# A change to a kernel

A Trainium2 kernel in raw Bass. Each change is traced through the code before it is run; then its result is given, and at the end why.

## The kernel

This version passes the check below. Parts that the changes do not touch are left out, as marked.

~~~python
from contextlib import ExitStack
import concourse.bass as bass
from concourse import mybir
P = 128
N = 2500
NT = -(-N // P)
NP = NT * P
BT = 4
BLK = BT * P
NB = NP // BLK
D = 256
DK = D // P
# ... lines 13 to 18 left out
TP = 4
NG = -(-E // (P * TP))
# ... lines 21 to 29 left out
E0 = 6
# ... lines 31 to 40 left out
N_WEIGHTS0 = 3 * E0 + 3
# ... lines 42 to 47 left out
COLS = {"bias0": 2, "rb1": 1, "eb1": 2 * E0, "eb2": 2 * E0, "ln1_g": 2, "ln1_b": 2, "ln2_g": 2, "ln2_b": 2,
        "bo": 2, "gb1": FK, "mb1": 2 * E1}
ROWS = {"rb2": E0, "qkvb": 3 * D, "b2": D, "alpha": 1, "beta": 1, "comp": NREL * NBASE}
# ... lines 51 to 72 left out
def windows(nc, engine, g, i, first=0):
# ... lines 74 to 79 left out
class Mem:
# ... lines 81 to 86 left out
    def cleared_sem(self, name):
        self.cleared.append(self.nc.alloc_semaphore(name=f"{self.prefix}_{name}"))
        return self.cleared[-1]
# ... lines 90 to 93 left out
def load_x(sp, d, g, b):
    sp.dma_start(g.x[:, b * BT:(b + 1) * BT, :],
                 d.x[b * BLK:(b + 1) * BLK, :].rearrange("(t p) c -> p t c", p=P)).then_inc(g.x_loaded[b], 16)
def stage_load(nc, d, g):
    with ExitStack() as ctx:
# ... lines 99 to 105 left out
        psC = m.ps("psC", [P, 512])
        loaded, line_loaded, chain = m.cleared_sem("loaded"), m.cleared_sem("line_loaded"), m.cleared_sem("chain")
        diag_ready, downs_ready, counted = m.cleared_sem("diag_ready"), m.cleared_sem("downs_ready"), m.cleared_sem("counted")
        with nc.Block() as block:
# ... lines 110 to 126 left out
            def _(dve):
# ... lines 128 to 138 left out
                t.mark(nc.vector.tensor_copy(count[:, :], psC[0:1, 0:1]))
# ... lines 140 to 143 left out
            def _(pe):
                pe.wait_ge(downs_ready, 1)
                nc.tensor.matmul(psC[0:1, 0:1], downs[:, :], ones[:, :], start=True, stop=True).then_inc(counted, 1)
        m.clear()
        nc.all_engine_barrier()
def stage_sort(nc, d, g):
    RN = 512
    with ExitStack() as ctx:
# ... lines 152 to 169 left out
        psD = m.ps("psD", [P, 512])
        shapes_ready, chain, zeroed = m.cleared_sem("shapes_ready"), m.cleared_sem("chain"), m.cleared_sem("zeroed")
        wide_ready, spread, seen, counted = m.cleared_sem("wide_ready"), m.cleared_sem("spread"), m.cleared_sem("seen"), m.cleared_sem("counted")
        ef_got, rec_ready, scattered = m.cleared_sem("ef_got"), m.cleared_sem("rec_ready"), m.cleared_sem("scattered")
        chain2, chain3, back, turned, efT_ready, stored = (m.cleared_sem(n) for n in
                                                           ("chain2", "chain3", "back", "turned", "efT_ready", "stored"))
        with nc.Block() as block:
# ... lines 177 to 189 left out
            def _(sp):
                with sp.If(sp.value_load(g.flags[0:1, 0:1], min_val=0, max_val=1)):
                    sp.wait_ge(zeroed, 1)
# ... lines 193 to 209 left out
            def _(dve):
                with dve.If(dve.value_load(g.flags[0:1, 0:1], min_val=0, max_val=1)):
                    nc.vector.memset(onesb[:, :], 1.0)
                    nc.vector.memset(rec[:, :], 0.0).then_inc(zeroed, 1)
# ... lines 214 to 216 left out
                    nc.vector.tensor_scalar(junk[:, 0:P], below[:, :], 0.0, None, ALU.is_gt).then_inc(zeroed, 1)
                    dve.wait_ge(zeroed, 2)
                    nc.vector.tensor_copy(below[:, :], junk[:, 0:P])
                    nc.vector.tensor_copy(dstF[:, :], g.dstI[:, :]).then_inc(zeroed, 1)
                    dve.wait_ge(zeroed, 3)
                    with dve.Fori(0, ET) as i:
# ... lines 223 to 232 left out
                        t.mark(nc.vector.scalar_tensor_tensor(out=same[:, :], in0=psD[:, 0:P], scalar=col[:, 0:1], in1=below[:, :],
# ... lines 234 to 264 left out
                    with dve.Fori(0, ET) as i:
                        dve.wait_ge(back, i * 16 + 16)
                        for c, to in enumerate((g.srcI, g.dstI, g.typI, g.ew)):
                            nc.vector.tensor_copy(to[:, ds(i, 1)], rec[:, c:c + 1])
                        dve.wait_ge(turned, i + 1)
                        nc.vector.tensor_copy(efT[:, :], psD[0:ED, 0:P]).then_inc(efT_ready, 1)
# ... lines 271 to 273 left out
            def _(pe):
                with pe.If(pe.value_load(g.flags[0:1, 0:1], min_val=0, max_val=1)):
                    pe.wait_ge(zeroed, 1)
                    with pe.Fori(0, ET) as i:
                        pe.wait_ge(wide_ready, i + 1)
                        nc.tensor.matmul(psD[:, 0:P], wide[:, :], g.ident[:, :], start=True, stop=True).then_inc(spread, 1)
# ... lines 280 to 284 left out
                    with pe.Fori(0, ET) as i:
                        pe.wait_ge(back, i * 16 + 16)
                        nc.tensor.transpose(psD[:, 0:P], rec[:, 4:4 + P], g.ident[:, :]).then_inc(turned, 1)
# ... lines 288 to 298 left out
SG = 16
SGG = SG // TP
NSG = ET // SG
LAG = SGG + 3
SLOTS = NG + LAG
VW = DH + 1
FAR = 1.5e38
INS = 2
RINGC = 9
BC = 2
CB = BC * P
NC = NP // CB
# ... lines 311 to 316 stand in the diff
    with ExitStack() as ctx:
        m = Mem(nc, ctx, "tab")
        xn = m.sb("xn", [P, 2, BT, D])
        xT = m.sb("xT", [P, 2, DK, BLK])
        stat = m.sb("stat", [P, BT, 6])
        mv = m.sb("mv", [P, 2, BT, 2])
        std = m.sb("std", [P, BT])
# ... lines 324 to 345 left out
        pidx = m.sb("pidx", [P, 1])
        tidx = m.sb("tidx", [P, ET])
        xt = m.sb("xt", [P, 8])
        winx = m.sb("winx", [P, XS])
        h_stored = [m.cleared_sem(f"h_stored{b}") for b in range(3)]
        psT = m.ps("psT", [P, DK, BLK])
        psH = m.ps("psH", [P, 4, 512])
# ... lines 353 to 362 stand in the diff
            t, j = divmod(c, CPT)
            if j in ACT_CH:
                eng.wait_ge(h_took_act, t * 2 + ACT_CH.index(j) + 1)
            elif j in DVE_CH:
                eng.wait_ge(h_took_dve, t * 2 + DVE_CH.index(j) + 1)
            else:
                eng.wait_ge(looped, t + 1)
        with nc.Block() as block:
            @block.gpsimd
            def _(pool):
# ... lines 373 to 382 left out
                nc.gpsimd.memset(zero[:, :], 0.0).then_inc(zero_ready, 1)
                pool.wait_ge(bias_ready, 1)
                for b in range(NB):
                    pool.wait_ge(xn_ready, b + 1)
                    xb = g.x[:, b * BT:(b + 1) * BT, :]
                    nc.gpsimd.tensor_tensor(xb, xb, biasR[:, :].unsqueeze(1).to_broadcast([P, BT, D]), ALU.add).then_inc(biased, 1)
            @block.vector
            def _(dve):
                t = Tally(ch)
                n = Tally(norm_chain)
                w = Tally(wr_chain)
                def norm(b):
                    dve.wait_ge(g.x_loaded[b], 16)
# ... lines 396 to 411 left out
                def relation(r):
                    wr = Wr[:, :, r * D:(r + 1) * D]
                    dve.wait_ge(wr_first, r + 1)
# ... lines 415 to 422 left out
                def take(tile, j):
                    c = tile * CPT + j
                    dve.wait_ge(h_made, c + 1)
                    if j == NCH:
                        dve.wait_ge(biased, tile // BT + 1)
                        nc.vector.tensor_tensor(g.x[:, tile, :], psH[:, c % 4, 0:D], g.x[:, tile, :], ALU.add).then_inc(looped, 1)
# ... lines 429 to 444 left out
                ins.then_inc(biasB_ready, 1)
# ... lines 446 to 448 left out
                dve.wait_ge(bias_made, 1)
                nc.vector.tensor_copy(biasR[:, :], psI[:, 1, 0:D]).then_inc(bias_ready, 1)
# ... lines 451 to 529 left out
                for tile in range(3, NT):
                    for j in (0, 2, 4):
                        take(tile, j)
                    if tile % BT == 1 and tile // BT + 1 < NB and tile >= BT:
# ... lines 534 to 543 left out
            def _(act):
# ... lines 545 to 562 left out
                for r in range(NREL):
                    c = ROW["comp"][0] + r * NBASE
                    nc.scalar.activation(Wr[:, :, r * D:(r + 1) * D], g.basis[:, 0, :, :], ACT.Identity,
                                         scale=g.rows[:, c:c + 1]).then_inc(wr_first, 1)
                    if r == 0:
                        take_turned(0)
                for tile in range(NT):
# ... lines 570 to 572 left out
                    if tile % BT == 1 and b + 1 < NB:
                        norm(b + 1)
                    if tile % BT == 2 and b + 1 < NB:
                        take_turned(b + 1)
            @block.tensor
            def _(pe):
# ... lines 579 to 606 left out
                pe.wait_ge(biasB_ready, 1)
# ... lines 608 to 610 left out
                ins.then_inc(bias_made, 1)
                pe.wait_ge(g.basis_loaded, 32)
                for tile in range(NT):
                    tile_sums(tile)
                    if tile == 2:
                        pe.wait_ge(extra_ready, 1)
                        nc.tensor.matmul(psI[:, 0, 0:P], pick0[:, :], g.ident[:, :], start=True, stop=True)
                        nc.tensor.matmul(psI[:, 0, P:2 * P], pickl[:, :], g.ident[:, :], start=True, stop=True).then_inc(extra_turned, 1)
                    if tile % BT == 2 and tile // BT + 1 < NB:
# ... lines 620 to 625 stand in the diff
                sp.dma_start(d.agg[0:NP, :].rearrange("(t p) c -> p t c", p=P),
                             zero[:, 0:D].unsqueeze(1).to_broadcast([P, NT, D])).then_inc(zeroed, 16)
                sp.dma_start(d.agg[NP:AGGR, :], zero[0:WG, 0:D]).then_inc(zeroed, 16)
# ... lines 629 to 639 stand in the diff
        m.clear()
        nc.all_engine_barrier()
def index_copies(nc, act, g, ixs, got, copied, i, slots=range(G)):
    for b in slots:
        act.wait_ge(got[b], i * 16 + 16)
        settle(act)
        nc.scalar.copy(ixs[:, b:b + 1], g.srcI[:, ds(i * G + (G + b), 1)]).then_inc(copied, 1)
# ... lines 647 to 663 left out
def stage_all_windows0(nc, d, g):
    with ExitStack() as ctx:
# ... lines 666 to 671 left out
        psG = m.ps("psG", [P, 512])
        copied, got, oh_ready, summed, part_ready, stored, zero_ready, zeroed = (m.cleared_sem(n) for n in (
            "copied", "got", "oh_ready", "summed", "part_ready", "stored", "zero_ready", "zeroed"))
        with nc.Block() as block:
            @block.scalar
            def _(act):
                with act.If(act.value_load(g.over[0:1, 0:1], min_val=0, max_val=2 * NP)):
                    nc.scalar.copy(ixs[:, :], g.idx0[:, 0:1]).then_inc(copied, 1)
                    with act.Fori(0, KS) as i:
                        act.wait_ge(summed, i + 1)
                        nc.scalar.copy(part[:, :], psG[0:W, 0:D]).then_inc(part_ready, 1)
# ... lines 683 to 686 left out
            def _(pool):
                with pool.If(pool.value_load(g.over[0:1, 0:1], min_val=0, max_val=2 * NP)):
                    nc.gpsimd.memset(zero[:, :], 0.0).then_inc(zero_ready, 1)
                    pool.wait_ge(zeroed, 32)
# ... lines 691 to 701 left out
            def _(sp):
                with sp.If(sp.value_load(g.over[0:1, 0:1], min_val=0, max_val=2 * NP)):
                    sp.wait_ge(zero_ready, 1)
                    sp.dma_start(d.agg[0:NP, :].rearrange("(t p) c -> p t c", p=P),
                                 zero[:, :].unsqueeze(1).to_broadcast([P, NT, D])).then_inc(zeroed, 16)
                    sp.dma_start(d.agg[NP:AGGR, :], zero[0:WG, :]).then_inc(zeroed, 16)
                    sp.wait_ge(zeroed, 32)
# ... lines 709 to 717 left out
            def _(pe):
                with pe.If(pe.value_load(g.over[0:1, 0:1], min_val=0, max_val=2 * NP)):
                    with pe.Fori(0, KS) as i:
                        pe.wait_ge(oh_ready, i + 1)
                        pe.wait_ge(got, i * 16 + 16)
                        nc.tensor.matmul(psG[0:W, 0:D], oh[:, :], hg[:, :], start=True, stop=True).then_inc(summed, 1)
# ... lines 724 to 775 left out
def blocks_order0():
    out = [("norm", 0, 0), ("turn", 0, 0)]
    for b in range(NB):
        out += [(what, b + by, e) for what, by, e in ORDER0 if 0 <= b + by < NB]
    last = NB - 1
    return out + [("post", last, 0), ("turn2", last, 0)] + [("q", last, n) for n in range(BT)] + [("rest", last, 0), ("low", last, 0)]
def order0(pace):
    out, todo, spent = [], list(range(NG)), 0.0
    for what, b, e in blocks_order0():
        if what == "norm":
            while todo and todo[0] <= READY_AFTER[b] + 1:
# ... lines 787 to 794 left out
def stage_sums_experts(nc, d, g, redo):
    with ExitStack() as ctx:
        p = "re0" if redo else "ex0"
        m = Mem(nc, ctx, p)
        if not redo:
# ... lines 800 to 820 left out
        r.p, r.m, r.k, r.gate, r.gateT = (m.sb("r_p", [P, BT, E0]), m.sb("r_m", [P, BT, 4]), m.sb("r_k", [P, 2, BT, E0]),
                                          m.sb("gate", [P, BT, E0]), m.sb("gateT", [E0, BLK]))
        r.shifted, r.p_ready = m.cleared_sem("shifted"), m.cleared_sem("p_ready")
        xn = m.sb("xn", [P, BT, D])
        xn2 = m.sb("xn2", [P, BT, D])
        xT = m.sb("xT", [P, DK, BLK])
        x2T = m.sb("x2T", [P, DK, BLK])
        rhT = m.sb("rhT", [P, BLK])
        h1 = m.sb("h1", [P, 2, DK, BLK])
        h2 = m.sb("h2", [P, 2, DK, BLK])
        acc = m.sb("acc", [P, BT, D])
        qkv = m.sb("qkv", [P, BT, 3 * D])
        q3 = m.sb("q3", [P, BT, 3, D], BF16)
        rest = xn2
        psG = m.ps("psG", [P, 512])
# ... lines 836 to 849 stand in the diff
                 "high_ready", "rest_ready", "mid_ready", "q3_ready", "kv_stored", "q3_stored", "later")
# ... lines 851 to 857 stand in the diff
         s.high_ready, s.rest_ready, s.mid_ready, s.q3_ready, s.kv_stored, s.q3_stored, s.later) = (m.cleared_sem(n) for n in names)
        CH = [min(P, TP * NG - c * P) for c in range(-(-TP * NG // P))]
        LAST = NB - 1
        order = blocks_order0() if redo else order0(5.6)
        half = {}
        for what, b, e in order:
            if what in ("A", "B"):
                for o in range(DK):
                    half[what, b, e, o] = len(half)
# ... lines 867 to 873 stand in the diff
                    program(eng)
            else:
                program(eng)
        with nc.Block() as block:
            @block.gpsimd
            def _(pool):
                if not redo:
# ... lines 881 to 888 left out
            def _(dve):
# ... lines 890 to 900 left out
                def take_nodes(n):
# ... lines 902 to 904 left out
                    nc.vector.tensor_copy(dT[:, n % 2, :], psM[:, n % 2 * P:n % 2 * P + P]).then_inc(s.dT_ready, 1)
                def borders(n):
                    dve.wait_ge(s.dT_ready, n + 1)
# ... lines 908 to 914 left out
                    dve.wait_ge(s.ne_ready, n + 1)
                    nc.vector.tensor_scalar(mk[:, n % 4, 1:P], ne[:, n % 2, 0:P - 1], -FAR, None, ALU.mult).then_inc(s.cut_ready, 1)
                def spots(i):
                    dve.wait_ge(db_got[i % 2], 16 * (i // 2 + 1))
                    if i >= 2:
                        dve.wait_ge(ohT_stored[i % 2], 16 * (i // 2))
                    nc.vector.tensor_scalar(ohT[:, i % 2, :], db[:, i % 2, :], g.qnode[:, 0:1], None, ALU.is_equal).then_inc(s.ohT_ready, 1)
# ... lines 922 to 928 stand in the diff
                        for n in pair(i - 1):
                            part_of(n)
                def moments(x, st, v, t, var_ready):
                    t.wait(dve)
                    for q in range(BT):
                        ins = nc.vector.bn_stats(st[:, q, :], x(q))
                    t.mark(ins)
# ... lines 936 to 939 left out
                def scaled(x, out, v, sd, rs, t):
                    t.mark(nc.vector.reciprocal(rs[:, :], sd[:, :]))
                    t.wait(dve)
                    for q in range(BT):
                        ins = nc.vector.tensor_scalar(out(q), x(q), v[:, q, 0:1], rs[:, q:q + 1], ALU.subtract, ALU.mult)
                    return ins
# ... lines 946 to 952 stand in the diff
                    t.mark(nc.vector.tensor_tensor(xb, xb, g.u[:, b * BT:(b + 1) * BT, :], ALU.add))
                    moments(lambda q: g.x[:, b * BT + q, :], stat, mv, t, s.var_ready)
                    dve.wait_ge(s.std_ready, b + 1)
                    scaled(lambda q: g.x[:, b * BT + q, :], lambda q: xn[:, q, :], mv, std, rstd, t).then_inc(s.xn_ready, 1)
                    t.close()
                def gates(b):
                    t = Tally(s.gate_chain, b, 20)
                    dve.wait_ge(s.logits, b + 1)
                    if b >= 1:
                        dve.wait_ge(s.c_used, b * E0 * BT)
                        dve.wait_ge(s.gate_turned, b)
                    gates_dve(nc, dve, g, r, t, b, E0, psW[:, 1, 0:BT * E0].rearrange("p (t e) -> p t e", t=BT), row(g, "rb2"), 2)
# ... lines 965 to 972 left out
                    mix_dve(nc, dve, r, t, E0, r.m[:, :, 0], r.m[:, :, 1], s.gate_ready)
                    dve.wait_ge(s.gate_ready, b + 1)
                    t.close()
                def add_x(b):
                    dve.wait_ge(s.c_used, (b + 1) * E0 * BT)
# ... lines 978 to 992 left out
                def add_biases(b):
# ... lines 994 to 996 left out
                    nc.vector.tensor_tensor(ub, ub, g.ab[:, :].unsqueeze(1).to_broadcast([P, BT, D]), ALU.add).then_inc(s.biased, 1)
                def sum_expert(b, e):
                    if e == 0:
                        dve.wait_ge(s.acc_ready, b + 1)
                    for q in range(BT):
                        n = (b * E0 + e) * BT + q
# ... lines 1003 to 1006 left out
                        nc.vector.scalar_tensor_tensor(out=acc[:, q, :], in0=psC[:, q, :], scalar=r.gate[:, q, e:e + 1],
# ... lines 1008 to 1025 left out
                def program(_):
                    if not redo:
# ... lines 1028 to 1036 left out
                        nc.vector.tensor_scalar(g.ab[:, :], psM[:, 0:D], row(g, "alpha"), None, ALU.mult).then_inc(s.ab_ready, 1)
                        dve.wait_ge(s.grp_turned, 1)
                        nc.vector.tensor_copy(g.qnode[:, :], psD[0:WQ, 384:385])
                        for c, n in enumerate(CH):
                            ins = nc.vector.tensor_copy(dT16[0:n, c, :], psD[0:n, c * P:(c + 1) * P])
# ... lines 1042 to 1068 left out
            def _(act):
# ... lines 1070 to 1077 left out
                def program(_):
                    for what, b, e in order:
                        if what == "group":
# ... lines 1081 to 1083 left out
                            nc.scalar.copy(part[:, b % SUMS, :], psG[0:WG, 0:D]).then_inc(s.part_ready, 1)
# ... lines 1085 to 1106 left out
                        if what == "mix":
                            act.wait_ge(s.gate_turned, b + 1)
                            nc.scalar.copy(r.gateT[:, :], psC[0:E0, 0:2, :].rearrange("p a c -> p (a c)")).then_inc(s.gateT_ready, 1)
# ... lines 1110 to 1132 left out
            def _(pe):
                def turn_nodes(n):
                    pe.wait_ge(s.rep_ready, n + 1)
                    pe.wait_ge(s.ab_ready, 1)
                    if n >= 2:
                        pe.wait_ge(s.dT_ready, n // 2 * 2)
                    nc.tensor.transpose(psM[:, n % 2 * P:n % 2 * P + P], rep[:, n % 2, :, :].rearrange("p t a -> p (t a)"), g.ident[:, :]).then_inc(s.rep_turned, 1)
                def group(i):
# ... lines 1141 to 1143 left out
                    for t in tiles(i):
                        last = t == tiles(i)[-1]
                        if last and i >= 1:
                            nc.tensor.matmul(psG[0:1, 0:D], g.follow[0:WG, i - 1:i], part[:, (i - 1) % SUMS, :], start=False, stop=False)
                        pe.wait_ge(got[t % RING0], 16 * (t // RING0 + 1))
                        ins = nc.tensor.matmul(psG[0:WG, 0:D], oh[:, i % 3, t % TP, :], hg[:, t % RING0, :], start=(t % TP == 0), stop=last)
# ... lines 1150 to 1152 left out
                def layer(what, b, e):
                    w, x = (g.w1, xT) if what == "A" else (g.w2, h1[:, e % 2, :, :])
# ... lines 1155 to 1163 left out
                def output(b, e):
                    pe.wait_ge(s.half_ready, half["B", b, e, 1] + 1)
                    for q in range(BT):
                        n = (b * E0 + e) * BT + q
                        if q % 2 == 0:
                            if e == 0:
                                pe.wait_ge(s.gateT_ready, b + 1)
                            else:
                                pe.wait_ge(s.c_used, n - BT + 2)
                        for k in range(DK):
                            ins = nc.tensor.matmul(psC[:, q, :], h2[:, e % 2, k, q * P:(q + 1) * P], g.w3[:, e, k, :],
                                                   start=(k == 0), stop=(k == DK - 1))
# ... lines 1176 to 1181 stand in the diff
                        pe.wait_ge(s.qkv_ready, b * BT + n)
                    elif n >= 2:
                        pe.wait_ge(s.qkv_ready, b * BT + n - 1)
                    for o, (a, c) in enumerate(((0, 512), (512, 768))):
                        for k in range(DK):
                            ins = nc.tensor.matmul(bank[:, o, 0:c - a], x2T[:, k, n * P:(n + 1) * P], g.wqkv[:, k, a:c],
                                                   start=(k == 0), stop=(k == DK - 1))
                    ins.then_inc(s.qkv_made, 1)
                def mix(b):
                    pe.wait_ge(s.gate_ready, b + 1)
# ... lines 1192 to 1198 stand in the diff
                                                  r.gate[:, q, :], g.ident[:, :])
                    ins.then_inc(s.gate_turned, 1)
                    pe.wait_ge(s.gateT_ready, b + 1)
                    for q in range(BT):
                        ins = nc.tensor.matmul(psW[:, q // 2, (q % 2) * D:(q % 2 + 1) * D], r.gateT[:, q * P:(q + 1) * P],
                                               g.b3[:, :], start=True, stop=True)
                    ins.then_inc(s.bias_mixed, 1)
                def program(_):
                    if not redo:
                        pe.wait_ge(s.boB_ready, 1)
                        for k in range(DK):
                            ins = nc.tensor.matmul(psM[:, k * P:(k + 1) * P], boB[:, k, :], g.ident[:, :], start=True, stop=True)
                        ins.then_inc(s.bo_made, 1)
                        pe.wait_ge(s.qrow_ready, 1)
                        nc.tensor.matmul(psD[0:WQ, 384:385], qrow[0:1, :], g.ident[0:1, 0:1], start=True, stop=True)
                        for c, n in enumerate(CH):
                            ins = nc.tensor.transpose(psD[0:n, c * P:(c + 1) * P], g.dstgrp[:, c * P:c * P + n], g.ident[:, :])
                        ins.then_inc(s.grp_turned, 1)
                    for what, b, e in order:
                        if what == "group":
                            group(b)
                        if what == "turn":
# ... lines 1221 to 1227 stand in the diff
                                pe.wait_ge(s.qkv_ready, (b - 1) * BT)
                            turn(nc, g, psW, lambda q: xn[:, q, :]).then_inc(s.turned, 1)
                        if what == "hidden":
                            pe.wait_ge(s.xT_ready, b + 1)
                            for k in range(DK):
                                ins = nc.tensor.matmul(psW[:, 0, :], g.rw1[:, k, :], xT[:, k, :], start=(k == 0), stop=(k == DK - 1))
                            ins.then_inc(s.hidden, 1)
                        if what in ("A", "B"):
                            layer(what, b, e)
                        if what == "logits":
                            pe.wait_ge(s.rhT_ready, b + 1)
                            for q in range(BT):
                                ins = nc.tensor.matmul(psW[:, 1, q * E0:(q + 1) * E0], rhT[:, q * P:(q + 1) * P], g.rw2[:, :],
# ... lines 1241 to 1246 left out
                        if what == "turn2":
                            pe.wait_ge(s.xn2_ready, b + 1)
                            pe.wait_ge(s.acc_ready, min(b + 2, NB))
# ... lines 1250 to 1256 left out
            def _(sp):
# ... lines 1258 to 1260 left out
                def load_nodes(i):
                    if i >= 2:
                        sp.wait_ge(s.ohT_ready, i - 1)
                    sp.dma_start(db[:, i % 2, :], d.dstT[0:1, i * TP * P:(i + 1) * TP * P].to_broadcast([WQ, TP * P])).then_inc(db_got[i % 2], 16)
                def keep_spots(i):
                    sp.wait_ge(s.ohT_ready, i + 1)
                    sp.dma_start(d.ohT[i * WQ:(i + 1) * WQ, :], ohT[:, i % 2, :]).then_inc(ohT_stored[i % 2], 16)
                def keep_masks(n):
                    sp.wait_ge(s.cut_ready, n + 1)
                    sp.dma_start(d.masks[n * P:(n + 1) * P, :], mk[:, n % 4, :]).then_inc(mk_stored[n % 4], 16)
                def load_sums(b):
# ... lines 1272 to 1286 stand in the diff
                def program(_):
                    if redo:
                        for b in range(NB):
                            sp.dma_start(g.x[:, b * BT:(b + 1) * BT, :],
                                         d.x1[b * BLK:(b + 1) * BLK, :].rearrange("(t p) c -> p t c", p=P)).then_inc(s.x_loaded, 16)
                            load_sums(b)
                        sp.wait_ge(s.sums_loaded, 16 * NB)
                    else:
# ... lines 1295 to 1300 left out
                        for i in range(2):
                            load_nodes(i)
                    for what, b, e in order:
                        if what == "group":
                            at = sp.value_load(g.win[0:1, b * TP:b * TP + 1], min_val=0, max_val=NP)
                            sp.wait_ge(s.part_ready, b + 1)
                            if b >= 1:
                                sp.wait_ge(s.stored, 16 * b)
                            sp.dma_start(d.agg[ds(at, WG), :], part[:, b % SUMS, :]).then_inc(s.stored, 16)
                            if b in READY_AFTER:
                                sp.wait_ge(s.stored, 16 * (b + 1))
                                load_sums(READY_AFTER.index(b))
# ... lines 1313 to 1321 stand in the diff
                        if what == "q" and e == BT - 1:
                            sp.wait_ge(s.qkv_ready, (b + 1) * BT)
                            if b >= 1:
                                sp.wait_ge(s.kv_stored, 16 * b)
                            sp.dma_start(d.kv[b * BLK:(b + 1) * BLK, :].rearrange("(t p) c -> p t c", p=P), qkv[:, :, D:3 * D]).then_inc(s.kv_stored, 16)
                        if what == "rest":
                            sp.wait_ge(s.biased, b + 1)
                            for v, to in ((g.x, d.x2), (g.u, d.u2)):
                                sp.dma_start(to[b * BLK:(b + 1) * BLK, :].rearrange("(t p) c -> p t c", p=P), v[:, b * BT:(b + 1) * BT, :]).then_inc(s.xu_stored, 16)
                        if what == "low":
# ... lines 1332 to 1334 left out
                            sp.dma_start(d.q3[b * (3 * BLK):(b + 1) * (3 * BLK), :].rearrange("(t p s) c -> p t s c", p=P, s=3),
                                         q3[:, :, :, :]).then_inc(s.q3_stored, 16)
                    sp.wait_ge(s.kv_stored, 16 * NB)
                    sp.wait_ge(s.q3_stored, 16 * NB)
                    sp.wait_ge(s.xu_stored, 32 * NB)
                    if not redo:
                        sp.wait_ge(s.stored, 16 * NG)
                        for sems, n in ((oh_stored, NG), (ohT_stored, NG), (mk_stored, NSG)):
# ... lines 1343 to 1358 stand in the diff
N_LOADED1 = 5
SEGMENTS = (
    (("att", 0),),
    (("wo", 0),),
    (("turnN", 0), ("f", 0), ("f", 1), ("y", 0), ("f", 2), ("y", 1)),
    (("f", 3), ("y", 2), ("f", 4), ("y", 3), ("f", 5), ("y", 4)),
    (("f", 6), ("y", 5), ("f", 7), ("y", 6), ("y", 7), ("norm", 0)),
# ... lines 1366 to 1385 left out
def stage_attention(nc, d, g, redo):
    with ExitStack() as ctx:
        m = Mem(nc, ctx, "rea" if redo else "att")
        if not redo:
# ... lines 1390 to 1396 left out
            S = m.sb("S", [P, 2, SG, H])
# ... lines 1398 to 1428 left out
        r.shifted, r.p_ready = m.cleared_sem("shifted"), m.cleared_sem("rp_ready")
# ... lines 1430 to 1432 left out
        psG = m.ps("psG", [P, 512])
        psR = m.ps("psR", [P, 3, 512])
        kv_got = [] if redo else [m.cleared_sem(f"kv_got{b}") for b in range(RINGC)]
        in_got = [m.cleared_sem(f"in_got{b}") for b in range(INS)]
        oh_got = [m.cleared_sem(f"oh_got{b}") for b in range(3)]
        mk_got = [m.cleared_sem(f"mk_got{b}") for b in range(2)]
        blk_got = [m.cleared_sem(f"blk_got{b}") for b in range(2)]
        names = ("filled", "ones_ready", "q_ready", "ep_made", "ep_ready", "added", "product", "reduced", "s_ready", "turned", "scanned", "m_ready",
# ... lines 1441 to 1447 left out
        (s.filled, s.ones_ready, s.q_ready, s.ep_made, s.ep_ready, s.added, s.product, s.reduced, s.s_ready, s.turned, s.scanned, s.m_ready,
# ... lines 1449 to 1453 left out
         s.a1_made, s.h1_ready, s.c_ready, s.c_used, s.out_ready, s.out_stored) = (m.cleared_sem(n) for n in names)
        psF, psL = psT[0:1, 0:P], psT[0:1, P:2 * P]
        psCol, psCarry = psT[:, P:P + 2], psT[0:1, P + 4:P + 4 + H * VW]
        order = order1(0 if redo else SLOTS)
        assert redo or all(e > DONE_AFTER[b] for what, b, e in order if what == "load")
        bank, before, last, turn_of = {}, {}, {}, 0
        for what, b, e in order:
            for unit in {"att": ("turnA",), "wo": ("wo",), "turnN": ("turnN",), "f": ("f",), "turnX": ("turnX",), "A": ("A",),
# ... lines 1462 to 1464 left out
                elif unit == "f":
# ... lines 1466 to 1478 left out
        def softmax(i, step):
            n = i // SGG - 1
            return n if i % SGG == step and 0 <= n < NSG else None
        def guarded(eng, program):
            if redo:
# ... lines 1484 to 1486 left out
                program(eng)
        with nc.Block() as block:
            @block.gpsimd
            def _(pool):
                if not redo:
                    for t in range(TE):
# ... lines 1493 to 1498 stand in the diff
            def _(dve):
                def heads(i):
                    return S[:, i // SGG % 2, i % SGG * TP:(i % SGG + 1) * TP, :]
                def keys(i):
                    return kv[:, i % RINGC * TP:i % RINGC * TP + TP, H:H + D]
                def add(i):
# ... lines 1505 to 1507 left out
                    nc.vector.tensor_tensor(k, k, epb[:, i % 2, :, :].unsqueeze(2).to_broadcast([P, TP, H, DH]), ALU.add).then_inc(s.added, 1)
                def multiply(i):
                    dve.wait_ge(s.added, i + 1)
# ... lines 1511 to 1701 left out
                def program(_):
                    if not redo:
# ... lines 1704 to 1728 left out
            def _(act):
                def slot_first(i):
# ... lines 1731 to 1742 left out
                    if 0 <= j < NG:
# ... lines 1744 to 1746 left out
                        nc.scalar.copy(part[:, j % 3, :], psG[0:WG, 0:H * VW]).then_inc(s.part_ready, 1)
                def features(i):
                    act.wait_ge(s.ep_made, i + 1)
                    if i >= 2:
                        act.wait_ge(s.added, i - 1)
# ... lines 1752 to 1761 left out
                def program(_):
                    if not redo:
# ... lines 1764 to 1805 left out
            def _(pe):
# ... lines 1807 to 1820 left out
                def sums(i):
# ... lines 1822 to 1826 left out
                    out = psG[:, 0:H * VW]
# ... lines 1828 to 1878 left out
                def program(_):
                    if not redo:
# ... lines 1881 to 1967 left out
            def _(sp):
# ... lines 1969 to 1990 left out
                def load_weights(i):
# ... lines 1992 to 1995 left out
                    if 4 + FK <= i < 4 + FK + E1:
                        e = i - 4 - FK
                        for w_sb, w in ((g.mw1, d.mw1), (g.mw2, d.mw2)):
                            sp.dma_start(w_sb[:, e, :, :], w[e].rearrange("(k p) o -> p k o", p=P)).then_inc(g.weights1, 16)
                def steps(features):
                    if not redo:
# ... lines 2002 to 2007 left out
                    for what, b, e in order:
                        j = b - LAG
                        if what == "slotA":
                            if (n := softmax(b, 2)) is not None and n + 2 < NSG:
# ... lines 2012 to 2020 left out
                        if what == "slotB" and b + INS < NG:
                            load_group(b + INS, features)
                            if not redo:
                                load_weights(b)
                        if what == "load":
                            if not redo:
                                sp.wait_ge(s.stored, 16 * e)
                            load_block(b)
                            if not redo:
# ... lines 2030 to 2033 left out
                    if not redo:
                        sp.wait_ge(s.stored, 16 * NG)
                    sp.wait_ge(s.out_stored, 16 * NC)
                if redo:
# ... lines 2038 to 2045 left out
def stage_all_windows1(nc, d, g):
    with ExitStack() as ctx:
# ... lines 2048 to 2054 left out
        psG = m.ps("psG", [P, 512])
        copied, got, pv_ready, summed, part_ready, stored, zero_ready, zeroed, moved = (m.cleared_sem(n) for n in (
            "copied", "got", "pv_ready", "summed", "part_ready", "stored", "zero_ready", "zeroed", "moved"))
        with nc.Block() as block:
            @block.scalar
            def _(act):
                with act.If(act.value_load(g.over[0:1, 0:1], min_val=0, max_val=2 * NP)):
                    nc.scalar.copy(ixs[:, :], g.srcI[:, 0:1]).then_inc(copied, 1)
                    with act.Fori(0, KS) as i:
                        act.wait_ge(summed, i + 1)
                        nc.scalar.copy(part[:, :], psG[0:W, 0:H * VW]).then_inc(part_ready, 1)
# ... lines 2066 to 2069 left out
            def _(pool):
                with pool.If(pool.value_load(g.over[0:1, 0:1], min_val=0, max_val=2 * NP)):
                    nc.gpsimd.memset(zero[:, :], 0.0).then_inc(zero_ready, 1)
                    pool.wait_ge(zeroed, 32)
# ... lines 2074 to 2084 left out
            def _(sp):
                with sp.If(sp.value_load(g.over[0:1, 0:1], min_val=0, max_val=2 * NP)):
                    sp.wait_ge(zero_ready, 1)
                    sp.dma_start(d.o[0:NP, :].rearrange("(t p) c -> p t c", p=P),
                                 zero[:, :].unsqueeze(1).to_broadcast([P, NT, H * VW])).then_inc(zeroed, 16)
                    sp.dma_start(d.o[NP:AGGR, :], zero[0:WG, :]).then_inc(zeroed, 16)
                    sp.wait_ge(zeroed, 32)
# ... lines 2092 to 2108 left out
            def _(pe):
                with pe.If(pe.value_load(g.over[0:1, 0:1], min_val=0, max_val=2 * NP)):
                    with pe.Fori(0, KS) as i:
                        pe.wait_ge(pv_ready, i + 1)
                        nc.tensor.matmul(psG[0:W, 0:H * VW], oh[:, :], pv[:, :, :].rearrange("p a c -> p (a c)"), start=True, stop=True).then_inc(summed, 1)
        m.clear()
        nc.all_engine_barrier()
def stage_scores(nc, d, g):
    with ExitStack() as ctx:
# ... lines 2118 to 2129 left out
        got = [m.cleared_sem(f"got{b}") for b in range(G)]
        qw_got = [m.cleared_sem(f"qw_got{b}") for b in range(G)]
        eft_got = [m.cleared_sem(f"eft_got{h}") for h in range(2)]
# ... lines 2133 to 2135 left out
        (s.copied, s.oh3_ready, s.turned, s.ohT_ready, s.ep_made, s.ep_ready, s.q_ready, s.with_ep, s.product,
         s.s_ready, s.ones) = (m.cleared_sem(n) for n in names)
# ... lines 2138 to 2265 left out
def stage_maximum(nc, d, g):
    NG = -(-ET // P)
    GT = [min(P, ET - P * j) for j in range(NG)]
    L = NG * H * P
    with ExitStack() as ctx:
# ... lines 2271 to 2286 left out
        filled = m.cleared_sem("filled")
        ch, tn, pk, bk = m.cleared_sem("chain"), m.cleared_sem("turned"), m.cleared_sem("picked"), m.cleared_sem("back")
# ... lines 2289 to 2405 left out
IN = {
    "x": ([NP, D], F32), "src": ([P, ET], I32), "dst": ([P, ET], I32), "typ": ([P, ET], I32), "ew": ([P, ET], F32),
    "line": ([P, LINE + 1], I32), "ef": ([EP, ED], F32), "eft": ([ED, EP], F32), "cols": ([P, NCOL], F32), "rows": ([1, NROW], F32),
    "basis": ([NBASE, D, D], F32), "loopw": ([D, D], F32), "rw1": ([D, RH], F32), "rw2": ([RH, E0], F32),
    "w1": ([E0, D, D], F32), "w2": ([E0, D, D], F32), "w3": ([E0, D, D], F32), "b3": ([E0, D], F32),
# ... lines 2411 to 2414 left out
def program(nc):
    d, g = Names(), Names()
    (d.x, d.src, d.dst, d.typ, d.ew, d.line, d.ef, d.eft, d.cols, d.rows, d.basis, d.loopw, d.rw1, d.rw2, d.w1, d.w2, d.w3, d.b3,
# ... lines 2418 to 2424 left out
    d.x1 = nc.dram_tensor("table_x", [NP, D], F32).ap()
# ... lines 2426 to 2428 left out
    d.masks = nc.dram_tensor("table_masks", [NSG * P, MK], BF16).ap()
# ... lines 2430 to 2433 left out
    with ExitStack() as ctx:
# ... lines 2435 to 2457 left out
        g.x_loaded = [m.sem(f"x_loaded{b}") for b in range(NB)]
# ... lines 2459 to 2462 left out
        g.weights0 = m.sem("weights0")
        g.rw1 = m.sb("rw1", [P, DK, RH])
        g.rw2 = m.sb("rw2", [P, E0])
        g.b3 = m.sb("b3", [E0, D])
# ... lines 2467 to 2473 left out
        with ExitStack() as experts:
# ... lines 2475 to 2479 left out
            g.experts = me.sb("experts", [P, 3 * E0, DK, D])
            g.w1, g.w2, g.w3 = (g.experts[:, j * E0:(j + 1) * E0, :, :] for j in range(3))
# ... lines 2482 to 2510 left out
def layout(i):
# ... lines 2512 to 2533 left out
    for name, source in {"basis": "L0_gnn_basis", "loopw": "L0_gnn_loop_weight", "rw1": "L0_ffn_router_w1", "rw2": "L0_ffn_router_w2",
                         "w1": "L0_ffn_expert_w1", "w2": "L0_ffn_expert_w2", "w3": "L0_ffn_expert_w3", "b3": "L0_ffn_expert_b3",
# ... lines 2536 to 2548 left out
~~~

## The check

Each version is built for the chip and then run in the instruction-level simulator with its race detector on. The run must end, and the outputs must be finite and agree with the reference within bounds. A version can fail by a data race, a semaphore race, a deadlock, NaN or inf, wrong values, a read of memory that it has not written, or a refusal by the build. The simulator fills memory that was never written with NaN and refuses most reads of bytes that still belong to an earlier tile. The race detector takes semaphore waits and drains, with what follows from them, as order. Queue order serves between TensorE's matmuls and transposes, except in the row-tile case below; on another engine it does not order a compute instruction's write after an earlier compute instruction's read, whatever the distance. It also counts as data races, when nothing orders them, two engines on one PSUM bank and 32-partition quadrant, reads included; two matmuls from different row tiles of one tiling mode into one bank and quadrant; and two Pool instructions in which different Q7 cores both read or both write the same 16 partitions, the cores being counted from each operand's start partition. A wait on an engine's compute instruction covers its earlier compute instructions. Most reads of SBUF or PSUM bytes last written under another tensor's name are refused, padding included.

## Change 1, to the kernel above

~~~diff
--- before.py
+++ after.py
@@ -311,6 +311,13 @@
 MK, HEAD, TAIL = 3 * P + 2, P + 2, 2 * P + 2
 READY_AFTER = [min(NG // NB * (b + 1) + b + 1, NG - 1) for b in range(NB)]
 NCH = NREL * D // 512
+FIRST_LATER = 10
+TABLES_FROM = READY_AFTER[0] + 1
+def weights0(d, g):
+    out = [(g.rw1[:, :, :], d.rw1.rearrange("(k p) o -> p k o", p=P)), (g.rw2[:, :], d.rw2), (g.b3[:, :], d.b3)]
+    for e in range(E0):
+        out += [(w_sb[:, e, :, :], w[e].rearrange("(k p) o -> p k o", p=P)) for w_sb, w in ((g.w1, d.w1), (g.w2, d.w2), (g.w3, d.w3))]
+    return out
 DONE_AFTER = [min(NG // NC * (b + 1) + b + 1, NG - 1) for b in range(NC)]
 LATE = (DONE_AFTER[0] + 1) * TP
 def stage_tables(nc, d, g):
@@ -353,10 +360,10 @@
         psI = m.ps("psI", [P, 2, 512])
         (shapes_ready, ch, norm_chain, picks_ready, ends_ready, extra_ready, extra_turned, dst_ready, moved, var_ready, std_ready,
          xn_ready, turned, xT_ready, wr_ready, h_made, h_took_dve, h_took_act, biased, bias_ready, biasB_ready,
-         bias_made, zero_ready, zeroed, wr_chain, wr_first, looped) = (m.cleared_sem(n) for n in (
+         bias_made, zero_ready, zeroed, wr_chain, wr_first, looped, x_kept) = (m.cleared_sem(n) for n in (
              "shapes_ready", "chain", "norm_chain", "picks_ready", "ends_ready", "extra_ready", "extra_turned", "dst_ready", "moved",
              "var_ready", "std_ready", "xn_ready", "turned", "xT_ready", "wr_ready", "h_made", "h_took_dve", "h_took_act",
-             "biased", "bias_ready", "biasB_ready", "bias_made", "zero_ready", "zeroed", "wr_chain", "wr_first", "looped"))
+             "biased", "bias_ready", "biasB_ready", "bias_made", "zero_ready", "zeroed", "wr_chain", "wr_first", "looped", "x_kept"))
         DVE_CH, ACT_CH = (0, 2), (1, 3)
         CPT = NCH + 1
         def took(eng, c):
@@ -620,6 +627,9 @@
                         turn_norm(tile // BT + 1)
             @block.sync
             def _(sp):
+                def keep_x(b):
+                    sp.wait_ge(looped, (b + 1) * BT)
+                    sp.dma_start(d.x1[b * BLK:(b + 1) * BLK, :].rearrange("(t p) c -> p t c", p=P), g.x[:, b * BT:(b + 1) * BT, :]).then_inc(x_kept, 16)
                 for b in range(1, NB):
                     load_x(sp, d, g, b)
                 sp.wait_ge(zero_ready, 1)
@@ -629,11 +639,19 @@
                 sp.dma_start(d.o[0:NP, :].rearrange("(t p) c -> p t c", p=P),
                              zero[:, :].unsqueeze(1).to_broadcast([P, NT, H * VW])).then_inc(zeroed, 16)
                 sp.dma_start(d.o[NP:AGGR, :], zero[0:WG, :]).then_inc(zeroed, 16)
+                later = weights0(d, g)
                 for tile in range(NT):
+                    if tile >= FIRST_LATER:
+                        for to, what in later[3 * (tile - FIRST_LATER):3 * (tile - FIRST_LATER) + 3]:
+                            sp.dma_start(to, what).then_inc(g.weights0, 16)
+                    if tile % BT == 0 and tile > 0:
+                        keep_x(tile // BT - 1)
                     sp.wait_ge(h_took_dve, 2 * tile + 2)
                     sp.wait_ge(h_took_act, 2 * tile + 2)
                     sp.dma_start(d.h[tile * P * NREL:(tile + 1) * P * NREL, :].rearrange("(p r) c -> p (r c)", r=NREL),
                                  hs[:, tile % 3, :]).then_inc(h_stored[tile % 3], 16)
+                keep_x(NB - 1)
+                sp.wait_ge(x_kept, 16 * NB)
                 sp.wait_ge(zeroed, 64)
                 for b in range(3):
                     sp.wait_ge(h_stored[b], 16 * (-(-(NT - b) // 3)))
@@ -836,14 +854,14 @@
         psW = m.ps("psW", [P, 2, 512])
         psH = m.ps("psH", [P, 3, 512])
         psC = m.ps("psC", [P, BT, D])
-        psD, psM = (psC[:, 2 * j:2 * j + 2, :].rearrange("p a c -> p (a c)") for j in range(2))
+        psD, psM = psC[:, 0:2, :].rearrange("p a c -> p (a c)"), psG[:, D:2 * D]
         mixed = psW[:, :, :].rearrange("p a c -> p (a c)").rearrange("p (t c) -> p t c", t=BT)
         got = [] if redo else [m.cleared_sem(f"got{b}") for b in range(RING0)]
         oh_stored, db_got, ohT_stored, mk_stored = ([] if redo else [m.cleared_sem(f"{name}{j}") for j in range(n)]
                                                     for name, n in (("oh_stored", 3), ("db_got", 2), ("ohT_stored", 2), ("mk_stored", 4)))
         names = ("oh_ready", "summed", "part_ready", "stored", "filled", "qrow_ready", "grp_turned", "grp_ready", "grp_stored", "rep_ready",
                  "rep_turned", "dT_ready", "ne_ready", "cut_ready", "ohT_ready", "boB_ready", "bo_made", "ab_ready",
-                 "biased", "xu_stored", "x_kept", "x_loaded", "sums_loaded",
+                 "biased", "xu_stored", "x_loaded", "sums_loaded",
                  "norm_chain", "gate_chain", "post_chain", "var_ready", "std_ready", "var2_ready", "std2_ready", "xn_ready", "xn2_ready",
                  "turned", "turned2", "xT_ready", "x2T_ready", "hidden", "rhT_ready", "logits", "gate_ready", "gate_turned", "gateT_ready",
                  "bias_mixed", "acc_ready", "acc_free", "half_made", "half_ready", "c_ready", "c_used", "qkv_made", "qkv_ready",
@@ -851,7 +869,7 @@
         s = Names()
         (s.oh_ready, s.summed, s.part_ready, s.stored, s.filled, s.qrow_ready, s.grp_turned, s.grp_ready, s.grp_stored, s.rep_ready,
          s.rep_turned, s.dT_ready, s.ne_ready, s.cut_ready, s.ohT_ready, s.boB_ready, s.bo_made, s.ab_ready,
-         s.biased, s.xu_stored, s.x_kept, s.x_loaded, s.sums_loaded,
+         s.biased, s.xu_stored, s.x_loaded, s.sums_loaded,
          s.norm_chain, s.gate_chain, s.post_chain, s.var_ready, s.std_ready, s.var2_ready, s.std2_ready, s.xn_ready, s.xn2_ready,
          s.turned, s.turned2, s.xT_ready, s.x2T_ready, s.hidden, s.rhT_ready, s.logits, s.gate_ready, s.gate_turned, s.gateT_ready,
          s.bias_mixed, s.acc_ready, s.acc_free, s.half_made, s.half_ready, s.c_ready, s.c_used, s.qkv_made, s.qkv_ready,
@@ -867,7 +885,10 @@
         def tiles(i):
             return range(i * TP, min((i + 1) * TP, TE))
         def pair(i):
-            return (2 * i - 4, 2 * i - 3) if 0 <= 2 * i - 4 < NSG else ()
+            n = 2 * (i - TABLES_FROM)
+            return (n, n + 1) if 0 <= n < NSG else ()
+        def spots_of(i):
+            return range(*(max(0, (k - TABLES_FROM) * NG // (NG - TABLES_FROM)) for k in (i, i + 1)))
         def guarded(eng, program):
             if redo:
                 with eng.If(eng.value_load(g.over[0:1, 0:1], min_val=0, max_val=2 * NP)):
@@ -922,7 +943,8 @@
                 def group(i):
                     if i + 2 < NG and i >= 1:
                         windows_of(i + 2)
-                    spots(i)
+                    for n in spots_of(i):
+                        spots(n)
                     for n in pair(i):
                         repeat(n)
                     for part_of in (take_nodes, borders, cuts):
@@ -946,7 +968,8 @@
                 def norm(b):
                     t = Tally(s.norm_chain, b, 3)
                     dve.wait_ge(s.sums_loaded, 16 * (NB if redo else b + 1))
-                    dve.wait_ge(s.x_loaded if redo else s.x_kept, 16 * NB)
+                    if redo:
+                        dve.wait_ge(s.x_loaded, 16 * NB)
                     if b >= 1:
                         dve.wait_ge(s.turned, b)
                     xb = g.x[:, b * BT:(b + 1) * BT, :]
@@ -1176,6 +1199,8 @@
                         ins.then_inc(s.c_ready, 1)
                 def project(b, n):
                     bank = psH if b == LAST and n % 2 == 1 else psW
+                    if n == 0 and b == 0 and not redo:
+                        pe.wait_ge(s.later, 64)
                     if n == 0:
                         pe.wait_ge(s.x2T_ready, b + 1)
                     elif b < LAST:
@@ -1192,7 +1217,6 @@
                     if b >= 1:
                         pe.wait_ge(s.c_used, b * E0 * BT)
                     elif not redo:
-                        pe.wait_ge(s.dT_ready, NSG)
                         pe.wait_ge(s.grp_ready, 1)
                     for q in range(BT):
                         ins = nc.tensor.transpose(psC[0:E0, 0:2, :].rearrange("p a c -> p (a c)")[:, q * P:(q + 1) * P],
@@ -1221,7 +1245,6 @@
                             pe.wait_ge(s.xn_ready, b + 1)
                             if b == 0 and not redo:
                                 pe.wait_ge(g.weights0, 16 * N_WEIGHTS0)
-                                pe.wait_ge(s.later, 64)
                             if b == 1:
                                 pe.wait_ge(s.acc_ready, 1)
                             if b >= 2:
@@ -1272,15 +1295,10 @@
                     sp.dma_start(g.u[:, b * BT:(b + 1) * BT, :],
                                  d.agg[b * BLK:(b + 1) * BLK, :].rearrange("(t p) c -> p t c", p=P)).then_inc(s.sums_loaded, 16)
                 def load_beside(i):
-                    if i < NB:
-                        x, there = g.x[:, i * BT:(i + 1) * BT, :], d.x1[i * BLK:(i + 1) * BLK, :].rearrange("(t p) c -> p t c", p=P)
-                        sp.dma_start(there, x).then_inc(s.x_kept, 16)
-                    for to, what in weights0(d, g)[3 * i:3 * i + 3]:
-                        sp.dma_start(to, what).then_inc(g.weights0, 16)
-                    if i == 7:
+                    if i == TABLES_FROM:
                         for j, w in enumerate((d.wq, d.wk, d.wv)):
                             sp.dma_start(g.wqkv[:, :, j * D:(j + 1) * D], w.rearrange("(k p) o -> p k o", p=P)).then_inc(s.later, 16)
-                    if i == 8:
+                    if i == TABLES_FROM + 1:
                         sp.dma_start(d.q3[3 * NP:3 * AGGR, :], g.none[0:WQ, :]).then_inc(s.later, 16)
                         for to, what in small(d, g):
                             sp.dma_start(to, what).then_inc(g.loaded1, 16)
@@ -1313,9 +1331,10 @@
                                 sp.wait_ge(s.sums_loaded, 16 * (READY_AFTER.index(b) + 1))
                             if 1 <= b < NG - 2:
                                 keep_windows(b + 2)
-                            keep_spots(b)
-                            if b + 2 < NG:
-                                load_nodes(b + 2)
+                            for n in spots_of(b):
+                                keep_spots(n)
+                                if n + 2 < NG:
+                                    load_nodes(n + 2)
                             for n in pair(b - 1):
                                 keep_masks(n)
                             load_beside(b)
@@ -1343,16 +1362,10 @@
                             for j, sem in enumerate(sems):
                                 sp.wait_ge(sem, 16 * len(range(j, n, len(sems))))
                         sp.wait_ge(s.grp_stored, 16 * len(CH))
-                        sp.wait_ge(s.x_kept, 16 * NB)
                         sp.wait_ge(s.later, 64)
                 guarded(sp, program)
         m.clear()
         nc.all_engine_barrier()
-def weights0(d, g):
-    out = [(g.rw1[:, :, :], d.rw1.rearrange("(k p) o -> p k o", p=P)), (g.rw2[:, :], d.rw2), (g.b3[:, :], d.b3)]
-    for e in range(E0):
-        out += [(w_sb[:, e, :, :], w[e].rearrange("(k p) o -> p k o", p=P)) for w_sb, w in ((g.w1, d.w1), (g.w2, d.w2), (g.w3, d.w3))]
-    return out
 def small(d, g):
     return ((g.rt[:, :, :], d.rt.rearrange("(k p) o -> p k o", p=P)), (g.mb2[:, :], d.mb2), (g.we[0:ED, :], d.we),
             (g.we[ED:ED + 1, :], d.be), (g.wo[:, :, :], d.wo.rearrange("(k p) o -> p k o", p=P)))
@@ -1493,6 +1506,8 @@
                         i = t // TP
                         if i >= RINGC and t % TP == 0:
                             pool.wait_ge(s.summed, i - RINGC + 1)
+                        elif i >= 3 and t % TP == 0:
+                            pool.wait_ge(s.added, i - 2)
                         nc.gpsimd.indirect_dma_start(kv[:, t % (RINGC * TP), H:H + 2 * D], None, d.kv[:, :],
                                                      bass.IndirectOffsetOnAxis(ap=g.srcI[:, t:t + 1], axis=0)).then_inc(kv_got[i % RINGC], 16)
             @block.vector
~~~

### Trace

1. Hunks in order.
- `FIRST_LATER`, `TABLES_FROM` and an earlier `weights0` are defined.
- `stage_tables` gains semaphore `x_kept`.
- SP in `stage_tables` gains `keep_x(b)` (`g.x` to `d.x1`) and loads of the expert weights (`g.weights0`).
- `psM` moves from `psC[:, 2:4, :]` to `psG[:, D:2 * D]`; `psD` stays.
- `s.x_kept` disappears from both name lists.
- `pair(i)` now starts at `TABLES_FROM`; `spots_of(i)` spreads the spots.
- DVE `group` loops over `spots_of(i)`; `norm` waits on `s.x_loaded` only under redo.
- PE `project(0, 0)` gains `pe.wait_ge(s.later, 64)`; `mix(0)` loses its `dT_ready` wait; the first turn loses its `later` wait.
- SP `load_beside` loses the x and weight copies; `keep_spots`/`load_nodes` follow `spots_of`; the final `x_kept` wait goes.
- Pool in the attention stage gains `pool.wait_ge(s.added, i - 2)`.

2. Weights in `stage_tables`. `weights0` returns 3 + 3·6 = 21 entries, and `N_WEIGHTS0` is 3·6 + 3 = 21. NP = 2560, so NT = 20 and NB = 5. At tile 10 the slice is 0:3, at tile 13 it is 9:12, at tile 16 it is 18:21, and from tile 17 it is empty. All 21 are issued, which gives 336 = 16·21, the value PE waits for in `pe.wait_ge(g.weights0, 16 * N_WEIGHTS0)`. Whether `g.experts` is allocated before this stage is in left-out lines.

3. `keep_x`. Does it read `g.x` before the last add? `looped` is incremented by `nc.vector.tensor_tensor(g.x[:, tile, :], ...)`, which runs after `biased` reached `tile // BT + 1`. At SP tile 4, `keep_x(0)` waits for looped 4, so tiles 0 to 3 are done. At tile 16, `keep_x(3)` waits for 16; the last call waits for 20. The SP stores held up behind it concern tile 4 onward, while looped 4 concerns tile 3, whose `hs` slot depends on stores already issued. No cycle shows. The stage waits for x_kept 80 and then meets `nc.all_engine_barrier()`, so dropping the wait in `norm` loses nothing.

4. Table schedule. E is left out, so NG is not known; take NG = 40 as an illustration. Then `READY_AFTER[0]` = 9, `TABLES_FROM` = 10 and NSG = 10 if ET = 160. `pair(10)` = (0, 1), `pair(14)` = (8, 9), `pair(15)` = (). `spots_of(10)` = range(0, 1), `spots_of(12)` = range(2, 4), `spots_of(39)` = range(38, 40): every spot occurs once. For two spots in one group, SP runs `keep_spots(2)`, `load_nodes(4)`, `keep_spots(3)`, `load_nodes(5)`, and DVE `spots(3)` needs db 3, loaded after `keep_spots(1)`. The dependences go backwards only.

5. `s.later`. Three weight loads plus one store give 64, issued at groups `TABLES_FROM` and `TABLES_FROM + 1`. PE waits at the first `project`. `order0` puts groups up to `READY_AFTER[0] + 1` before norm 0; the one after must precede "q", which left-out lines decide. A cycle is not shown by printed lines.

6. New place of `psM`. `psG = m.ps("psG", [P, 512])` is one 2 KiB bank. The sums occupy `psG[0:WG, 0:D]`, and `psM` is columns 256 to 511 of the same bank, all 128 partitions. The widest use is `psM[:, 0:D]`, which fits. So TensorE, ACT and DVE now share one bank and at least quadrant 0. The Trainium skill's PSUM page says two engines in one bank and quadrant collide even at disjoint columns, reads included, and disjoint columns do not help.

7. Accumulation first: could a transpose clear the written bits of an open group? The group's matmuls are issued in one loop, `start=(t % TP == 0), stop=last`, with no `turn_nodes` between them in the printed loop. A transpose before or after that loop does not split the sum, and the next group starts fresh. No wrong sum arises on this ground.

8. DVE reads of `psM` against PE writes of `psG`. DVE `take_nodes(n)` does `nc.vector.tensor_copy(dT[:, n % 2, :], psM[...]).then_inc(s.dT_ready, 1)`. In DVE `group(i)` the order is `windows_of(i + 2)`, spots, `repeat` of `pair(i)`, then `take_nodes` of `pair(i - 1)`. With the illustration, DVE group 11 reads `psM` for nodes 0 and 1. What does PE do then? PE `group(11)` or `group(12)` issues `nc.tensor.matmul(psG[0:WG, 0:D], oh[:, i % 3, t % TP, :], ...)`. Its printed wait is `got[t % RING0]`, a gather. The `oh` blocks it needs come from `windows_of`, two DVE groups earlier, so that data is ready before `take_nodes` runs. The only printed PE waits on `dT_ready` are in `turn_nodes`, `if n >= 2: pe.wait_ge(s.dT_ready, n // 2 * 2)`, which guard a later transpose and what PE issues after it, not a group matmul issued before it. Three lines at the head of PE `group` are left out; they are unchanged and date from when `psM` lay in another bank, so nothing in the diff adds the order there.

9. ACT as a third party. ACT does `nc.scalar.copy(part[:, b % SUMS, :], psG[0:WG, 0:D]).then_inc(s.part_ready, 1)`. Neither `take_nodes` nor `turn_nodes` prints a wait on `part_ready`; `turn_nodes` waits on `rep_ready`, `ab_ready` and `dT_ready`, all DVE counts. If the transposes of a pair are issued after the group's last matmul, PE writes `psM` while ACT still reads the sums. If they are issued before it, the DVE read of the pair can meet a later group's matmuls. Where the call stands is left out, but each placement leaves a pair of engines in the bank, and the DVE read can also coincide with the ACT read.

10. The prologue. PE writes `psM` for `boB` and increments `bo_made`; DVE reads `psM[:, 0:D]` into `g.ab` and increments `ab_ready`. On PE only `turn_nodes` waits for `ab_ready`; between the prologue and group 0 PE prints no such wait. DVE then still has to copy `psD`. Group 0's matmuls into the same bank may therefore run beside that read, unless the first windows are made after it; that line is left out.

11. The lost `dT_ready` wait in `mix`. `psC[0:E0, 0:2, :]` no longer shares with `psM`, and `psD` is still covered by `grp_ready`. That removal is consistent with the move.

12. Pool wait. At i = 3, `added` 1 is needed; it depends on `add(0)`, whose gather was issued at i = 0. For i up to 8 each wait points three groups back, so nothing circles.

13. Weighing. Counts, stores and the moved loads hold. The move of `psM` into the bank of `psG` was paired with a removed guard on the old bank and no added guard on the new one. The forecast is a data race: a PSUM bank conflict in the sums stage, between DVE reading `psM` (or PE transposing into it) and PE or ACT working on the group sums. A possible wait in left-out lines is the main doubt; a deadlock over `s.later` ranks far behind.

Verdict before the run: it fails with a data race (chance of passing: 14 in 100).

### Result

The version failed with a data race.

~~~text
PsumBankConflict: PSUM bank conflict (core 0): PE WRITE(ex0_psG) and the earlier DVE READ(ex0_psG) both use PSUM bank 0, partitions 0-31, and nothing orders them: the earlier instruction is DVE instruction #219 and engine PE is only synchronized with DVE instructions through #215.
Prior Instruction I-2594 : DVE TensorScalarPtr wait:S[ex0_bo_made]>=1 out=[dt.float32@e0_ab_set:[[256, 128], [1, 256]]] in=[dt.float32@ex0_psG_set+256:[[512, 128], [1, 256]], dt.float32@g_rows_set+1030:[[1064, 128], [1, 1]]] op0=AluOpType.mult reverse0=False op1=AluOpType.bypass reverse1=False apply_transpose=False is_tensor_scalar_addr=False is_scalar_tensor_tensor=False is_tensor_tensor_scan=False negate_second_output=False  update:S[ex0_ab_ready]++1
Current Instruction I-4829 :  PE Matmult wait:S[ex0_got0]>=16 out=[dt.float32@ex0_psG_set:[[512, 42], [1, 256]]] in=[dt.float32@ex0_hg_set:[[4096, 128], [1, 256]], dt.float32@ex0_oh_set:[[504, 128], [1, 42]]] start_tensor_calc=True stop_tensor_calc=False tile_size=(128, 64) tile_position=(0, 0) 
~~~

## Trying a fix

Step 10 found it: `ex0_ab_ready` tags DVE #219, reading `ex0_psG_set+256`; PE, synchronized only through #215, starts a group after `ex0_got0`. Steps 8 and 9 name the sibling conflicts. PE must wait before switching halves of `psG`; with this layout, those switches are the places.

~~~diff
--- before.py
+++ after.py
@@ -1157,5 +1157,5 @@
                 def turn_nodes(n):
                     pe.wait_ge(s.rep_ready, n + 1)
-                    pe.wait_ge(s.ab_ready, 1)
+                    pe.wait_ge(s.part_ready, TABLES_FROM + n // 2 + 1)
                     if n >= 2:
                         pe.wait_ge(s.dT_ready, n // 2 * 2)
@@ -1165,4 +1165,6 @@
                     if i >= 1:
                         pe.wait_ge(s.part_ready, i)
+                    for n in pair(i - 1)[-1:]:
+                        pe.wait_ge(s.dT_ready, n + 1)
                     for t in tiles(i):
                         last = t == tiles(i)[-1]
@@ -1239,4 +1241,5 @@
                             ins = nc.tensor.transpose(psD[0:n, c * P:(c + 1) * P], g.dstgrp[:, c * P:c * P + n], g.ident[:, :])
                         ins.then_inc(s.grp_turned, 1)
+                        pe.wait_ge(s.ab_ready, 1)
                     for what, b, e in order:
                         if what == "group":
~~~

PE now passes `ab_ready` before group 0, `part_ready` of group i before the transposes of `pair(i)`, and `dT_ready` of that pair before the matmuls of group i + 1. That orders PE, ACT and DVE on the bank. The counts assume that PE transposes `pair(i)` after the matmuls of group i, which is likely but left out; another placement could deadlock or leave a race. At most two spots fall in a group, so no cycle is expected. Chance of passing: 77 in 100.

The patched version passed the check.

The run confirms that the three waits together end without conflict or deadlock; the patched version was not run on a chip. The patch cures the reported fault and keeps the move of `psM` and the later tables. It gives up overlap between the group sums and the copies out of the bank. The two waits for the pairs of steps 8 and 9 were not tested alone, and their counts were written for a guessed place of `turn_nodes`. That the run ends bears the guess out: had PE come to the transposes of `pair(i)` before the matmuls of group i, the wait for `part_ready` of group i would never have been met. "At most two spots fall in a group" rests on `NG`, which follows from the left-out `E`.

## Why change 1 failed

The bytes are disjoint. The deciding rule comes from the check's text and the Trainium skill's PSUM page: two engines in one bank and 32-partition quadrant conflict, whatever the columns, unless their accesses are ordered.

Before the change `psM` was `psC[:, 2:4, :]`, a bank apart from `psG`, so the sums needed no wait on its readers. `pe.wait_ge(s.dT_ready, NSG)` in `mix` kept the later writes of `output` off it.

On a chip an overlap would raise `PSUM_COLLISION` and could corrupt the read; whether these two overlap in time is not run.

The trace in hindsight. The forecast was right. Step 6 decided it, and step 10 names the very pair reported, hedged by a left-out line on when the first windows are made; the result settles that doubt against the code. Steps 8 and 9 propose further pairs, resting on left-out lines of PE `group` and on the unseen place of `turn_nodes`; no run reported them, and none tested them apart from the first. Step 5 left a `later` cycle open; the patched version keeps that wait and ends. Steps 2 to 4 recount: 21 loads give 336, and `spots_of(39)` under the illustrative NG 40 is 38 and 39. Step 11 is wrong in its reason: `psC[0:E0, 0:2, :]` is the bank of `psD` and did not share with `psM` before the change either. What the removed `dT_ready` wait kept off `psM` was the later writes of `output` into `psC[:, 2:4, :]`; its conclusion, that the removal fits the move, stands.

To carry over. When a PSUM view is moved into another tensor's bank, list every engine access to both views by bank and quadrant, prologue included, and find what orders each cross-engine pair that shares a quadrant, be it one wait or a chain of them; disjoint columns do not separate them.
